# A change to a kernel

A Trainium2 kernel in raw Bass. Each change is traced through the code before it is run; then its result is given, and at the end why.

## The kernel

This version passes the check below.

~~~python
from contextlib import ExitStack
import numpy as np
import concourse.bass as bass
from concourse import mybir
F32 = mybir.dt.float32
F32R = mybir.dt.float32r
I32 = mybir.dt.int32
ALU = mybir.AluOpType
ACT = mybir.ActivationFunctionType
SUMMED = (2, 10, 15, 16, 21, 25)
P = 128
D = 128
QUAD = 32
GROUP = 4
TILE = 128
HALVES = 2
STEP = TILE * HALVES
SLOTS = 2
AHEAD = 3
PARTS = 2
def dlrm_kernel(nc, ins, out):
    n_samples, n_tables = ins["ids"].shape
    feats = n_tables + 1
    cols = feats - 1
    n_pairs = feats * cols // 2
    steps = n_samples // STEP
    turns = (steps - 2) // SLOTS
    tables = [ins[f"tbl_{t}"] for t in range(n_tables)]
    hid1, hid2 = ins["W_top2"].shape
    m1, m2 = hid1 // P, hid2 // P
    summed = list(SUMMED)
    K = len(summed)
    rows_p = 125
    chunks = [tables[t].shape[0] // rows_p for t in summed]
    assert all(tables[t].shape[0] == rows_p * c for t, c in zip(summed, chunks))
    chunk_at = [sum(chunks[:j]) for j in range(K)]
    max_chunks = max(chunks)
    gathered = [t for t in range(n_tables) if t not in summed]
    NG = len(gathered)
    rows = [(0, 0)] + [(1 + i, 1 + t) for i, t in enumerate(gathered)]
    batches = []
    for place, feat in rows:
        if batches and len(batches[-1]) < 4 and batches[-1][-1][1] == feat - 1:
            batches[-1].append((place, feat))
        else:
            batches.append([(place, feat)])
    NB = len(batches)
    gathers_of = [sum(place > 0 for place, _ in b) for b in batches]
    batches_of = [(NB + 1) // 2, NB // 2]
    tables_of = [(K + 1) // 2, K // 2]
    GPT = 8
    NGR = TILE // GROUP // GPT
    MLP_USES = [m1 // 2 + m2 // 2 + 1, m1 // 2 + m2 // 2]
    base_of = [sum(cols - e for e in range(f)) for f in range(cols)]
    ZC = 4
    native = ZC * (P // QUAD)
    folded = cols - native
    fold_at = [((native - 1 - i) // 4, QUAD * ((native - 1 - i) % 4), folded - i) for i in range(folded)]
    assert all(n <= native - i for i, (_, _, n) in enumerate(fold_at))
    PAIRS_DONE = 16 * folded
    with ExitStack() as ctx:
        def sb(name, shape, dt=F32):
            return ctx.enter_context(nc.sbuf_tensor(name, shape, dt))
        def ps(name, shape):
            return ctx.enter_context(nc.psum_tensor(name, shape, F32))
        def sem(name):
            return ctx.enter_context(nc.semaphore(name))
        def sems(name, n):
            return [sem(f"{name}{i}") for i in range(n)]
        ident = sb("ident", [P, P])
        row_number = {c: sb(f"row_number{c}", [rows_p, c]) for c in sorted(set(chunks))}
        w1_parts = [sb(f"w1_part{q}", [P, ZC + 1, hid1], F32R) for q in range(PARTS)]
        w2_parts = [sb(f"w2_part{q}", [P, m1, hid2], F32R) for q in range(PARTS)]
        w_parts = [w1_parts, w2_parts]
        w3 = sb("w3", [P, m2])
        b1 = sb("b1", [P, m1])
        b2 = sb("b2", [P, m2])
        parts = [sb(f"parts{q}", [rows_p, sum(chunks), D], F32R) for q in range(PARTS)]
        ids = [sb(f"ids{s}", [P, HALVES, n_tables], I32) for s in range(SLOTS)]
        ids_wide = sb("ids_wide", [P, K, STEP], I32)
        rows_in = [sb(f"rows_in{s}", [P, 1 + NG, D]) for s in range(HALVES)]
        onehot = [sb(f"onehot{q}", [rows_p, max_chunks, STEP], F32R) for q in range(AHEAD)]
        XT = sb("XT", [P, STEP, QUAD])
        dense_T = [sb(f"dense_T{s}", [P, STEP]) for s in range(SLOTS)]
        z = sb("z", [P, ZC, STEP])
        z_parts = [sb(f"z_part{q}", [P, ZC + 1, STEP], F32R) for q in range(PARTS)]
        h1_parts = [sb(f"h1_part{q}", [P, m1, STEP], F32R) for q in range(PARTS)]
        short = sb("short", [P, folded, STEP])
        h1 = sb("h1", [P, m1, STEP])
        w1_dense_again = h1[:, :, :].rearrange("p m b -> p (m b)")[:, 0:hid1]
        assert folded * STEP == (ZC + 1) * hid1 and ZC * STEP == m1 * hid2
        w_stage = [short[:, :, :].rearrange("p f b -> p (f b)").rearrange("p (c n) -> p c n", n=hid1),
                   z[:, :, :].rearrange("p c b -> p (c b)").rearrange("p (c n) -> p c n", n=hid2)]
        h2 = h1[:, 0:m2, :]
        y = [short[QUAD:QUAD + 1, s, :] for s in range(SLOTS)]
        turned = [ps(f"turned{q}", [P, 4, TILE]) for q in range(2)]
        grams = [ps(f"grams{q}", [P, GPT, P]) for q in range(2)]
        sums = [ps(f"sums{q}", [P, STEP]) for q in range(2)]
        ident_made = sem("ident_made")
        rows_numbered = sem("rows_numbered")
        weights_in = sem("weights_in")
        tables_in = sems("tables_in", K)
        high_cut = sem("high_cut")
        low_cut = sem("low_cut")
        w1_cleared = sem("w1_cleared")
        weights_high = sem("weights_high")
        weights_cut = sem("weights_cut")
        z_high = sem("z_high")
        z_cut = sem("z_cut")
        h1_cut = sem("h1_cut")
        dense_merged = sem("dense_merged")
        pad_set = sem("pad_set")
        ids_in = sems("ids_in", SLOTS)
        ids_wide_in = sem("ids_wide_in")
        dense_in = sems("dense_in", HALVES)
        rows_gathered = [sems(f"rows_gathered{k}_", NB) for k in range(HALVES)]
        rows_free = sems("rows_free", HALVES)
        gather_go = sem("gather_go")
        load_go = sem("load_go")
        onehot_made = sem("onehot_made")
        summed_up = sems("summed_up", 2)
        sums_out = sems("sums_out", 2)
        tiles_turned = sems("tiles_turned", 2)
        turned_out = sems("turned_out", 2)
        dots_summed = sems("dots_summed", 2)
        dots_out = sems("dots_out", 2)
        pairs_moved = sem("pairs_moved")
        y_stored = sems("y_stored", SLOTS)
        WEIGHT_LOADS = cols + 6
        block = ctx.enter_context(nc.Block())
        def stage_of(j):
            room = XT[:, :, :].rearrange("p b f -> p (b f)")
            return room[0:rows_p, chunk_at[j] * D:(chunk_at[j] + chunks[j]) * D]
        def part_of(part, j):
            return parts[part][:, chunk_at[j]:chunk_at[j] + chunks[j], :].rearrange("p c d -> p (c d)")
        ONEHOTS = [("onehot", j, j % 2) for j in range(K)]
        LAYERS = ([("layer1", m, m % 2) for m in range(m1)] + [("layer2", m, m % 2) for m in range(m2)]
                  + [("layer3", 0, 0)])
        def uses(items, q, upto=None):
            names = [item[:2] for item in items]
            end = names.index(upto) if upto else len(items)
            return sum(item[2] == q for item in items[:end])
        def use_number(step, what, i, q):
            if isinstance(step, int) and step == 0:
                return uses(ONEHOTS, q, (what, i))
            after = isinstance(step, int) and step == steps
            return (uses(ONEHOTS, q) + uses(ONEHOTS + LAYERS, q) * (step - 1)
                    + uses(LAYERS if after else ONEHOTS + LAYERS, q, (what, i)))
        def wait(eng, semaphore, value):
            if not (isinstance(value, int) and value == 0):
                eng.wait_ge(semaphore, value)
        def wait_past(eng, semaphore, value):
            wait(eng, semaphore, max(value, 0) if isinstance(value, int) else value)
        def all_steps(eng, body):
            body(0, 0, 0)
            with eng.Fori(0, turns) as r:
                body(r * SLOTS + 1, r, 1)
                body(r * SLOTS + 2, r + 1, 0)
            body(steps - 1, turns, 1)
        @block.sync
        def _(sp):
            def load_ids(step, s):
                sp.dma_start(ids[s][:, :, :],
                             ins["ids"][bass.ds(step * STEP, STEP), :].rearrange("(h p) f -> p h f", p=P)
                             ).then_inc(ids_in[s], 16)
            def load_dense(step, h):
                if not (isinstance(step, int) and step == 0):
                    sp.wait_ge(rows_free[h], step)
                    sp.sem_inc(load_go, 1)
                sp.dma_start(rows_in[h][:, 0, :],
                             ins["r_dense_features"][bass.ds(step * STEP + h * TILE, TILE), :]
                             ).then_inc(dense_in[h], 16)
            def load_ids_wide(step):
                ids_of = ins["ids_summed"][:, bass.ds(step * STEP, STEP)]
                sp.dma_start(ids_wide[:, :, :], ids_of.rearrange("(o k) b -> o k b", o=1)
                             .broadcast_to([P, K, STEP])).then_inc(ids_wide_in, 16)
            load_ids(0, 0)
            load_ids_wide(0)
            for j in range(K):
                sp.dma_start(stage_of(j), tables[summed[j]].rearrange("(p c) d -> p (c d)", p=rows_p)
                             ).then_inc(tables_in[j], 16)
            for h in range(HALVES):
                load_dense(0, h)
            load_ids(1, 1)
            sp.wait_ge(w1_cleared, 1)
            for f in range(cols):
                c, at, n = (f // 4, QUAD * (f % 4) + f + 1, cols - f) if f < native else fold_at[f - native]
                sp.dma_start(w_stage[0][at:at + n, c, :],
                             ins["W_top1"][D + base_of[f]:D + base_of[f] + n, :]).then_inc(weights_in, 16)
            sp.dma_start(w_stage[0][:, ZC, :], ins["W_top1"][0:D, :]).then_inc(weights_in, 16)
            sp.dma_start(w1_dense_again, ins["W_top1"][D + n_pairs:, :]).then_inc(weights_in, 16)
            sp.dma_start(w_stage[1], ins["W_top2"].rearrange("(c p) n -> p c n", p=P)).then_inc(weights_in, 16)
            with nc.allow_non_contiguous_dma(reason="896 single numbers, once"):
                sp.dma_start(w3[:, :], ins["W_top3"].rearrange("(c p) o -> p (c o)", p=P)).then_inc(weights_in, 16)
                sp.dma_start(b1[:, :], ins["b_top1"].rearrange("(c p) -> p c", p=P)).then_inc(weights_in, 16)
                sp.dma_start(b2[:, :], ins["b_top2"].rearrange("(c p) -> p c", p=P)).then_inc(weights_in, 16)
            def body(step, s, rows_ahead=True, ids_ahead=True):
                if rows_ahead:
                    sp.wait_ge(onehot_made, K * (step + 1))
                    sp.sem_inc(load_go, 1)
                    load_ids_wide(step + 1)
                    load_dense(step + 1, 0)
                    load_dense(step + 1, 1)
                if ids_ahead:
                    load_ids(step + SLOTS, s)
                if not (isinstance(step, int) and step == 0):
                    store_y(step - 1, 1 - s)
                for q in range(2):
                    sp.wait_ge(dots_out[q], HALVES * NGR * (step + 1))
                for i, (c, at, n) in enumerate(fold_at):
                    g = native + i + 1
                    sp.dma_start(z[at:at + n, c, :], short[g:g + n, i, :]).then_inc(pairs_moved, 16)
            def store_y(step, s):
                sp.wait_ge(sums_out[0], use_number(step + 1, "layer3", 0, 0) + 1)
                sp.sem_inc(load_go, 1)
                sp.dma_start(out[bass.ds(step * STEP, STEP), :].rearrange("b o -> o b"), y[s]
                             ).then_inc(y_stored[s], 16)
            body(0, 0)
            with sp.Fori(0, turns - 1) as r:
                body(r * SLOTS + 1, 1)
                body(r * SLOTS + 2, 0)
            body(steps - 3, 1)
            body(steps - 2, 0, ids_ahead=False)
            body(steps - 1, 1, rows_ahead=False, ids_ahead=False)
            store_y(steps - 1, 1)
            for s in range(SLOTS):
                sp.wait_ge(y_stored[s], 16 * (turns + 1))
        @block.gpsimd
        def _(pool):
            def gather(step, s, h):
                if not (isinstance(step, int) and step == 0):
                    pool.wait_ge(rows_free[h], step)
                    pool.sem_inc(gather_go, 1)
                for i, b in enumerate(batches):
                    for place, feat in b:
                        if place:
                            t = feat - 1
                            pool.indirect_dma_start(
                                out=rows_in[h][:, place, :], out_offset=None, in_=tables[t],
                                in_offset=bass.IndirectOffsetOnAxis(ap=ids[s][:, h, t:t + 1], axis=0)
                            ).then_inc(rows_gathered[h][i], 16)
            nc.gpsimd.memset(ident[:, :], 0.0).then_inc(ident_made, 1)
            for n, col in row_number.items():
                nc.gpsimd.iota(col[:, :], [[1, n]], base=0, channel_multiplier=n,
                               allow_small_or_imprecise_dtypes=True).then_inc(rows_numbered, 1)
            pool.wait_ge(ident_made, 1)
            nc.gpsimd.affine_select(out=ident[:, :], in_=ident[:, :], compare_op=ALU.not_equal, fill=1.0,
                                    base=0, pattern=[[-1, P]], channel_multiplier=1).then_inc(ident_made, 1)
            def gather_turn(r):
                for s in range(SLOTS):
                    pool.wait_ge(ids_in[s], 16 * (r + 1))
                    pool.sem_inc(gather_go, 1)
                    for h in range(HALVES):
                        gather(r * SLOTS + s, s, h)
            gather_turn(0)
            with pool.Fori(1, turns + 1) as r:
                gather_turn(r)
        def copy_turned(eng, copy, q, step, s, h, i):
            if i < NB:
                b = batches[i]
                eng.wait_ge(tiles_turned[q], batches_of[q] * (step * HALVES + h) + i // 2 + 1)
                half = slice(h * TILE, (h + 1) * TILE)
                if i == 0:
                    copy(dense_T[s][:, half], turned[q][:, 0, :])
                f = b[0][1]
                copy(XT[:, half, f:f + len(b)],
                     turned[q][:, 0:len(b), :].rearrange("p f b -> p b f")).then_inc(turned_out[q], 1)
        def copy_dots(eng, copy, q, step, h, tiles=range(NGR)):
            for i in tiles:
                eng.wait_ge(dots_summed[i % 2], NGR // 2 * (step * HALVES + h) + i // 2 + 1)
                for j in (2 * q, 2 * q + 1):
                    at = h * TILE + i * GPT * GROUP + j
                    samples = slice(at, at + (GPT - 1) * GROUP + 1, GROUP)
                    block_of = grams[i % 2][QUAD * j:QUAD * j + feats, :, j * cols:(j + 1) * cols]
                    for quad in range(4):
                        copy(z[QUAD * quad:QUAD * quad + feats, :, samples],
                             block_of[:, :, quad:native:4].rearrange("p t f -> p f t"))
                    last = copy(short[0:feats, :, samples], block_of[:, :, native:].rearrange("p t f -> p f t"))
                last.then_inc(dots_out[q], 1)
        @block.scalar
        def _(act):
            def copy(o, i):
                return nc.scalar.copy(o, i)
            for j in range(K):
                act.wait_ge(tables_in[j], 16)
                nc.scalar.copy(part_of(0, j), stage_of(j)).then_inc(high_cut, 1)
            def copy_onehot(step, j):
                act.wait_ge(summed_up[j % 2], use_number(step, "onehot", j, j % 2) + 1)
                copy(XT[:, :, 1 + summed[j]], sums[j % 2][:, :]).then_inc(sums_out[j % 2], 1)
            def cut_weights_high():
                act.wait_ge(weights_in, 16 * WEIGHT_LOADS)
                act.wait_ge(dense_merged, 1)
                for stage, (high, _) in zip(w_stage, w_parts):
                    nc.scalar.copy(high[:, :, :], stage).then_inc(weights_high, 1)
            def cut_z_high(step, s):
                act.wait_ge(pairs_moved, PAIRS_DONE * step)
                nc.scalar.copy(z_parts[0][:, 0:ZC, :], z[:, :, :])
                nc.scalar.copy(z_parts[0][:, ZC, :], dense_T[s][:, :]).then_inc(z_high, 1)
            def layer(step, what, to, b, n):
                for m in range(0, n, 2):
                    act.wait_ge(summed_up[0], use_number(step, what, m, 0) + 1)
                    for h in to:
                        last = nc.scalar.activation(h[:, m, :], sums[0][:, :], ACT.Relu, bias=b[:, m:m + 1])
                    last.then_inc(sums_out[0], 1)
            def layer3(step, r, s):
                act.wait_ge(summed_up[0], use_number(step, "layer3", 0, 0) + 1)
                wait(act, y_stored[s], 16 * r)
                copy(y[s], sums[0][0:1, :]).then_inc(sums_out[0], 1)
            def body(step, r, s):
                behind = not (isinstance(step, int) and step == 0)
                if not behind:
                    act.wait_ge(low_cut, K)
                    for j in range(K):
                        copy_onehot(step, j)
                for k in range(3):
                    copy_turned(act, copy, 0, step, s, 0, 2 * k)
                    if behind:
                        copy_onehot(step, k)
                if not behind:
                    cut_weights_high()
                else:
                    for j in range(3, K):
                        copy_onehot(step, j)
                        if j == 3:
                            cut_z_high(step, 1 - s)
                    layer(step, "layer1", (h1_parts[0], h1), b1, m1)
                if not behind:
                    act.wait_ge(pad_set, 2)
                copy_dots(act, copy, 0, step, 0)
                copy_turned(act, copy, 0, step, s, 1, 0)
                if behind:
                    layer(step, "layer2", (h2,), b2, m2)
                copy_turned(act, copy, 0, step, s, 1, 2)
                copy_turned(act, copy, 0, step, s, 1, 4)
                if behind:
                    layer3(step, r - (1 - s), 1 - s)
                copy_dots(act, copy, 0, step, 1)
            all_steps(act, body)
            cut_z_high(steps, 1)
            layer(steps, "layer1", (h1_parts[0], h1), b1, m1)
            layer(steps, "layer2", (h2,), b2, m2)
            layer3(steps, turns, 1)
        @block.vector
        def _(dve):
            def copy(o, i):
                return nc.vector.tensor_copy(o, i)
            def make_onehot(step, j):
                if j % K == 0:
                    dve.wait_ge(ids_wide_in, 16 * (step + 1 + j // K))
                if j >= AHEAD:
                    former = j - AHEAD
                    dve.wait_ge(summed_up[former % 2], use_number(step, "onehot", former, former % 2) + 1)
                t = j % K
                col = row_number[chunks[t]]
                for c in range(chunks[t]):
                    last = nc.vector.tensor_scalar(onehot[j % AHEAD][:, c, :], ids_wide[0:rows_p, t, :],
                                                   col[:, c:c + 1], None, ALU.is_equal)
                last.then_inc(onehot_made, 1)
            nc.vector.memset(w_stage[0][:, 0:ZC, :], 0.0).then_inc(w1_cleared, 1)
            dve.wait_ge(rows_numbered, len(row_number))
            for j in range(AHEAD):
                make_onehot(0, j)
            for j in range(K):
                dve.wait_ge(high_cut, j + 1)
                nc.vector.tensor_tensor(part_of(1, j), stage_of(j), part_of(0, j).bitcast(F32), ALU.subtract
                                        ).then_inc(low_cut, 1)
            dve.wait_ge(low_cut, K)
            nc.vector.memset(XT[:, :, feats:], 0.0).then_inc(pad_set, 1)
            def cut_z_low(step, s):
                dve.wait_ge(z_high, step)
                nc.vector.tensor_tensor(z_parts[1][:, 0:ZC, :], z[:, :, :],
                                        z_parts[0][:, 0:ZC, :].bitcast(F32), ALU.subtract)
                nc.vector.tensor_tensor(z_parts[1][:, ZC, :], dense_T[s][:, :],
                                        z_parts[0][:, ZC, :].bitcast(F32), ALU.subtract).then_inc(z_cut, 1)
            def relu(step, what, m, b, to):
                dve.wait_ge(summed_up[1], use_number(step, what, m, 1) + 1)
                for h in to:
                    last = nc.vector.tensor_scalar(h[:, m, :], sums[1][:, :], b[:, m:m + 1], 0.0,
                                                   ALU.add, ALU.max)
                last.then_inc(sums_out[1], 1)
            def layer1(step):
                for m in range(m1):
                    if m % 2:
                        relu(step, "layer1", m, b1, (h1_parts[0], h1))
                    dve.wait_ge(sums_out[m % 2], use_number(step, "layer1", m, m % 2) + 1)
                    nc.vector.tensor_tensor(h1_parts[1][:, m, :], h1[:, m, :],
                                            h1_parts[0][:, m, :].bitcast(F32), ALU.subtract
                                            ).then_inc(h1_cut, 1)
            def layer2(step):
                for m in range(1, m2, 2):
                    relu(step, "layer2", m, b2, (h2,))
            def cut_weights_low():
                dve.wait_ge(weights_in, 16 * WEIGHT_LOADS)
                nc.vector.tensor_tensor(w_stage[0][:, ZC, :], w_stage[0][:, ZC, :], w1_dense_again, ALU.add
                                        ).then_inc(dense_merged, 1)
                for i, (stage, (_, low)) in enumerate(zip(w_stage, w_parts)):
                    dve.wait_ge(weights_high, i + 1)
                    high = w_parts[i][0]
                    nc.vector.tensor_tensor(low[:, :, :], stage, high[:, :, :].bitcast(F32), ALU.subtract
                                            ).then_inc(weights_cut, 1)
                dve.wait_ge(weights_cut, 2)
                nc.vector.memset(z[:, :, :], 0.0).then_inc(pad_set, 1)
            def body(step, r, s, ahead=True):
                behind = not (isinstance(step, int) and step == 0)
                if not behind:
                    for j in range(AHEAD, K):
                        make_onehot(step, j)
                for k in range(3):
                    copy_turned(dve, copy, 1, step, s, 0, 2 * k + 1)
                    if behind and AHEAD + k < K:
                        make_onehot(step, AHEAD + k)
                if not behind:
                    cut_weights_low()
                else:
                    cut_z_low(step, 1 - s)
                if ahead:
                    for j in range(K, K + AHEAD - 1):
                        make_onehot(step, j)
                if behind:
                    layer1(step)
                else:
                    dve.wait_ge(pad_set, 2)
                copy_dots(dve, copy, 1, step, 0, range(2))
                if ahead:
                    make_onehot(step, K + AHEAD - 1)
                copy_dots(dve, copy, 1, step, 0, range(2, NGR))
                copy_turned(dve, copy, 1, step, s, 1, 1)
                copy_turned(dve, copy, 1, step, s, 1, 3)
                if behind:
                    layer2(step)
                copy_turned(dve, copy, 1, step, s, 1, 5)
                copy_dots(dve, copy, 1, step, 1)
            body(0, 0, 0)
            with dve.Fori(0, turns) as r:
                body(r * SLOTS + 1, r, 1)
                body(r * SLOTS + 2, r + 1, 0)
            body(steps - 1, turns, 1, ahead=False)
            cut_z_low(steps, 1)
            layer1(steps)
            layer2(steps)
        @block.tensor
        def _(pe):
            def onehot_sums(step, j, frees=False):
                q = j % 2
                if isinstance(step, int) and step == 0:
                    pe.wait_ge(low_cut, j + 1)
                pe.wait_ge(onehot_made, K * step + j + 1)
                wait(pe, sums_out[q], use_number(step, "onehot", j, q))
                for c in range(chunks[j]):
                    for part in range(PARTS):
                        if frees and (c, part) == (0, 1):
                            last.then_inc(rows_free[0], 1)
                        last = nc.tensor.matmul(sums[q][:, :], parts[part][:, chunk_at[j] + c, :],
                                                onehot[j % AHEAD][:, c, :], start=(c == 0 and part == 0),
                                                stop=(c == chunks[j] - 1 and part == PARTS - 1))
                last.then_inc(summed_up[q], 1)
            def transposes(step, h, i):
                if i == 0:
                    pe.wait_ge(dense_in[h], 16 * (step + 1))
                if i < NB:
                    pe.wait_ge(rows_gathered[h][i], 16 * gathers_of[i] * (step + 1))
                if i < NB:
                    q = i % 2
                    wait(pe, turned_out[q], batches_of[q] * (step * HALVES + h) + i // 2)
                    for n, (place, _) in enumerate(batches[i]):
                        last = nc.tensor.transpose(turned[q][:, n, :], rows_in[h][:, place, :], ident[:, :])
                    last.then_inc(tiles_turned[q], 1)
            def dot_products(step, h, frees):
                for q in range(2):
                    pe.wait_ge(turned_out[q], batches_of[q] * (step * HALVES + h + 1))
                    if h == 0:
                        last_table = max(j for j in range(K) if j % 2 == q)
                        pe.wait_ge(sums_out[q], use_number(step, "onehot", last_table, q) + 1)
                for i in range(NGR):
                    q = i % 2
                    for reader in range(2):
                        wait_past(pe, dots_out[reader], NGR * (step * HALVES + h) + i - 1)
                    for t in range(GPT):
                        b0 = h * TILE + (i * GPT + t) * GROUP
                        four = XT[:, b0:b0 + GROUP, :]
                        last = nc.tensor.matmul(grams[q][:, t, 0:GROUP * cols].rearrange("p (b f) -> p b f", f=cols),
                                                four.rearrange("p b f -> p (b f)"), four[:, :, 0:cols], start=True, stop=True)
                        if i == t == 0 and frees:
                            last.then_inc(rows_free[h], 1)
                    last.then_inc(dots_summed[q], 1)
            PASSES = ((0, 0), (1, 0), (0, 1))
            def layer1(step):
                pe.wait_ge(z_cut, step)
                for m in range(m1):
                    q = m % 2
                    pe.wait_ge(sums_out[q], use_number(step, "layer1", m, q))
                    for c in range(ZC + 1):
                        for i, (w, x) in enumerate(PASSES):
                            last = nc.tensor.matmul(sums[q][:, :], w1_parts[w][:, c, m * P:(m + 1) * P],
                                                    z_parts[x][:, c, :], start=(c == i == 0),
                                                    stop=(c == ZC and i == len(PASSES) - 1))
                    last.then_inc(summed_up[q], 1)
            def layer2(step, m):
                if m == 0:
                    pe.wait_ge(h1_cut, m1 * step)
                q = m % 2
                pe.wait_ge(sums_out[q], use_number(step, "layer2", m, q))
                for c in range(m1):
                    for i, (w, x) in enumerate(PASSES):
                        last = nc.tensor.matmul(sums[q][:, :], w2_parts[w][:, c, m * P:(m + 1) * P],
                                                h1_parts[x][:, c, :], start=(c == i == 0),
                                                stop=(c == m1 - 1 and i == len(PASSES) - 1))
                last.then_inc(summed_up[q], 1)
            def layer3(step, frees=False):
                for q in range(2):
                    pe.wait_ge(sums_out[q], use_number(step, "layer2", m2 - 2 + q, q) + 1)
                pe.wait_ge(sums_out[0], use_number(step, "layer3", 0, 0))
                for c in range(m2):
                    last = nc.tensor.matmul(sums[0][0:1, :], w3[:, c:c + 1], h2[:, c, :],
                                            start=(c == 0), stop=(c == m2 - 1))
                    if c == 0 and frees:
                        last.then_inc(rows_free[1], 1)
                last.then_inc(summed_up[0], 1)
            pe.wait_ge(ident_made, 2)
            def body(step, r, s):
                behind = not (isinstance(step, int) and step == 0)
                if not behind:
                    for j in range(K):
                        onehot_sums(step, j)
                    pe.wait_ge(pad_set, 1)
                for k in range(3):
                    transposes(step, 0, 2 * k)
                    transposes(step, 0, 2 * k + 1)
                    if behind:
                        onehot_sums(step, k, frees=(k == 2))
                if behind:
                    for j in range(3, K):
                        onehot_sums(step, j)
                if behind:
                    layer1(step)
                dot_products(step, 0, not behind)
                for k in range(3):
                    transposes(step, 1, 2 * k)
                    transposes(step, 1, 2 * k + 1)
                    if behind and k < m2:
                        layer2(step, k)
                if behind:
                    layer3(step, frees=True)
                else:
                    pe.wait_ge(weights_cut, 2)
                dot_products(step, 1, not behind)
            all_steps(pe, body)
            layer1(steps)
            layer2(steps, 0)
            layer2(steps, 1)
            layer3(steps)
def kernel(**inputs):
    import concourse.bacc as bacc
    from concourse.bass_utils import run_bass_kernel_spmd
    nc = bacc.Bacc("TRN2", target_bir_lowering=False, num_devices=1)
    given = dict(inputs, ids_summed=np.asarray(inputs["ids"]).T[list(SUMMED)])
    arrays, ins = {}, {}
    for name, value in given.items():
        a = np.ascontiguousarray(value)
        arrays[f"in_{name}"] = a
        ins[name] = nc.dram_tensor(f"in_{name}", a.shape, mybir.dt.from_np(a.dtype), kind="ExternalInput").ap()
    n = arrays["in_ids"].shape[0]
    out = nc.dram_tensor("out_y", (n, 1), F32, kind="ExternalOutput").ap()
    dlrm_kernel(nc, ins, out)
    return run_bass_kernel_spmd(nc, [arrays], core_ids=[0]).results[0]["out_y"]
~~~

## The check

Each version is built for the chip and then run in the instruction-level simulator with its race detector on. The run must end, and the outputs must be finite and agree with the reference within bounds. A version can fail by a data race, a semaphore race, a deadlock, NaN or inf, wrong values, a read of memory that it has not written, or a refusal by the build. The simulator fills memory that was never written with NaN and refuses most reads of bytes that still belong to an earlier tile. The race detector takes semaphore waits and drains, with what follows from them, as order. Queue order serves between TensorE's matmuls and transposes, except in the row-tile case below; on another engine it does not order a compute instruction's write after an earlier compute instruction's read, whatever the distance. It also counts as data races, when nothing orders them, two engines on one PSUM bank and 32-partition quadrant, reads included; two matmuls from different row tiles of one tiling mode into one bank and quadrant; and two Pool instructions in which different Q7 cores both read or both write the same 16 partitions, the cores being counted from each operand's start partition. A wait on an engine's compute instruction covers its earlier compute instructions. Most reads of SBUF or PSUM bytes last written under another tensor's name are refused, padding included.

## Change 1, to the kernel above

~~~diff
--- before.py
+++ after.py
@@ -7,7 +7,7 @@
 I32 = mybir.dt.int32
 ALU = mybir.AluOpType
 ACT = mybir.ActivationFunctionType
-SUMMED = (2, 10, 15, 16, 21, 25)
+SUMMED = (24, 2, 10, 15, 16, 21, 25)
 P = 128
 D = 128
 QUAD = 32
@@ -34,7 +34,6 @@
     chunks = [tables[t].shape[0] // rows_p for t in summed]
     assert all(tables[t].shape[0] == rows_p * c for t, c in zip(summed, chunks))
     chunk_at = [sum(chunks[:j]) for j in range(K)]
-    max_chunks = max(chunks)
     gathered = [t for t in range(n_tables) if t not in summed]
     NG = len(gathered)
     rows = [(0, 0)] + [(1 + i, 1 + t) for i, t in enumerate(gathered)]
@@ -47,10 +46,8 @@
     NB = len(batches)
     gathers_of = [sum(place > 0 for place, _ in b) for b in batches]
     batches_of = [(NB + 1) // 2, NB // 2]
-    tables_of = [(K + 1) // 2, K // 2]
     GPT = 8
     NGR = TILE // GROUP // GPT
-    MLP_USES = [m1 // 2 + m2 // 2 + 1, m1 // 2 + m2 // 2]
     base_of = [sum(cols - e for e in range(f)) for f in range(cols)]
     ZC = 4
     native = ZC * (P // QUAD)
@@ -77,21 +74,22 @@
         b2 = sb("b2", [P, m2])
         parts = [sb(f"parts{q}", [rows_p, sum(chunks), D], F32R) for q in range(PARTS)]
         ids = [sb(f"ids{s}", [P, HALVES, n_tables], I32) for s in range(SLOTS)]
-        ids_wide = sb("ids_wide", [P, K, STEP], I32)
+        ids_wide = sb("ids_wide", [P, K - 1, STEP], I32)
         rows_in = [sb(f"rows_in{s}", [P, 1 + NG, D]) for s in range(HALVES)]
-        onehot = [sb(f"onehot{q}", [rows_p, max_chunks, STEP], F32R) for q in range(AHEAD)]
+        onehot = [sb(f"onehot{q}", [rows_p, max(chunks[q::AHEAD]), STEP], F32R) for q in range(AHEAD)]
         XT = sb("XT", [P, STEP, QUAD])
         dense_T = [sb(f"dense_T{s}", [P, STEP]) for s in range(SLOTS)]
         z = sb("z", [P, ZC, STEP])
         z_parts = [sb(f"z_part{q}", [P, ZC + 1, STEP], F32R) for q in range(PARTS)]
         h1_parts = [sb(f"h1_part{q}", [P, m1, STEP], F32R) for q in range(PARTS)]
         short = sb("short", [P, folded, STEP])
-        h1 = sb("h1", [P, m1, STEP])
+        h1 = sb("h1", [P, 2, STEP])
         w1_dense_again = h1[:, :, :].rearrange("p m b -> p (m b)")[:, 0:hid1]
         assert folded * STEP == (ZC + 1) * hid1 and ZC * STEP == m1 * hid2
         w_stage = [short[:, :, :].rearrange("p f b -> p (f b)").rearrange("p (c n) -> p c n", n=hid1),
                    z[:, :, :].rearrange("p c b -> p (c b)").rearrange("p (c n) -> p c n", n=hid2)]
-        h2 = h1[:, 0:m2, :]
+        assert m2 == 2
+        h2 = h1
         y = [short[QUAD:QUAD + 1, s, :] for s in range(SLOTS)]
         turned = [ps(f"turned{q}", [P, 4, TILE]) for q in range(2)]
         grams = [ps(f"grams{q}", [P, GPT, P]) for q in range(2)]
@@ -111,7 +109,7 @@
         dense_merged = sem("dense_merged")
         pad_set = sem("pad_set")
         ids_in = sems("ids_in", SLOTS)
-        ids_wide_in = sem("ids_wide_in")
+        ids_wide_in = sems("ids_wide_in", 2)
         dense_in = sems("dense_in", HALVES)
         rows_gathered = [sems(f"rows_gathered{k}_", NB) for k in range(HALVES)]
         rows_free = sems("rows_free", HALVES)
@@ -170,18 +168,21 @@
                 sp.dma_start(rows_in[h][:, 0, :],
                              ins["r_dense_features"][bass.ds(step * STEP + h * TILE, TILE), :]
                              ).then_inc(dense_in[h], 16)
-            def load_ids_wide(step):
-                ids_of = ins["ids_summed"][:, bass.ds(step * STEP, STEP)]
-                sp.dma_start(ids_wide[:, :, :], ids_of.rearrange("(o k) b -> o k b", o=1)
-                             .broadcast_to([P, K, STEP])).then_inc(ids_wide_in, 16)
+            def load_ids_wide(step, last):
+                of, n = (slice(K - 1, K), 1) if last else (slice(0, K - 1), K - 1)
+                sp.dma_start(ids_wide[:, 0:n, :],
+                             ins["ids_summed"][of, bass.ds(step * STEP, STEP)].rearrange("(o k) b -> o k b", o=1)
+                             .broadcast_to([P, n, STEP])).then_inc(ids_wide_in[last], 16)
             load_ids(0, 0)
-            load_ids_wide(0)
+            load_ids_wide(0, 0)
             for j in range(K):
                 sp.dma_start(stage_of(j), tables[summed[j]].rearrange("(p c) d -> p (c d)", p=rows_p)
                              ).then_inc(tables_in[j], 16)
             for h in range(HALVES):
                 load_dense(0, h)
             load_ids(1, 1)
+            sp.wait_ge(onehot_made, 1)
+            load_ids_wide(0, 1)
             sp.wait_ge(w1_cleared, 1)
             for f in range(cols):
                 c, at, n = (f // 4, QUAD * (f % 4) + f + 1, cols - f) if f < native else fold_at[f - native]
@@ -198,8 +199,11 @@
                 if rows_ahead:
                     sp.wait_ge(onehot_made, K * (step + 1))
                     sp.sem_inc(load_go, 1)
-                    load_ids_wide(step + 1)
+                    load_ids_wide(step + 1, 0)
                     load_dense(step + 1, 0)
+                    sp.wait_ge(onehot_made, K * (step + 1) + 1)
+                    sp.sem_inc(load_go, 1)
+                    load_ids_wide(step + 1, 1)
                     load_dense(step + 1, 1)
                 if ids_ahead:
                     load_ids(step + SLOTS, s)
@@ -297,11 +301,14 @@
                 nc.scalar.copy(z_parts[0][:, 0:ZC, :], z[:, :, :])
                 nc.scalar.copy(z_parts[0][:, ZC, :], dense_T[s][:, :]).then_inc(z_high, 1)
             def layer(step, what, to, b, n):
-                for m in range(0, n, 2):
-                    act.wait_ge(summed_up[0], use_number(step, what, m, 0) + 1)
+                for m in range(n):
+                    q = m % 2
+                    act.wait_ge(summed_up[q], use_number(step, what, m, q) + 1)
+                    if what == "layer1" and m >= 2:
+                        act.wait_ge(h1_cut, m1 * (step - 1) + m - 1)
                     for h in to:
-                        last = nc.scalar.activation(h[:, m, :], sums[0][:, :], ACT.Relu, bias=b[:, m:m + 1])
-                    last.then_inc(sums_out[0], 1)
+                        last = nc.scalar.activation(h[:, m if h is h1_parts[0] else m % 2, :], sums[q][:, :], ACT.Relu, bias=b[:, m:m + 1])
+                    last.then_inc(sums_out[q], 1)
             def layer3(step, r, s):
                 act.wait_ge(summed_up[0], use_number(step, "layer3", 0, 0) + 1)
                 wait(act, y_stored[s], 16 * r)
@@ -312,21 +319,22 @@
                     act.wait_ge(low_cut, K)
                     for j in range(K):
                         copy_onehot(step, j)
+                else:
+                    for j in range(K - 3):
+                        copy_onehot(step, j)
                 for k in range(3):
                     copy_turned(act, copy, 0, step, s, 0, 2 * k)
                     if behind:
-                        copy_onehot(step, k)
-                if not behind:
+                        copy_onehot(step, K - 3 + k)
+                if behind:
+                    cut_z_high(step, 1 - s)
+                    act.wait_ge(z_cut, step)
+                else:
                     cut_weights_high()
-                else:
-                    for j in range(3, K):
-                        copy_onehot(step, j)
-                        if j == 3:
-                            cut_z_high(step, 1 - s)
-                    layer(step, "layer1", (h1_parts[0], h1), b1, m1)
-                if not behind:
                     act.wait_ge(pad_set, 2)
                 copy_dots(act, copy, 0, step, 0)
+                if behind:
+                    layer(step, "layer1", (h1_parts[0], h1), b1, m1)
                 copy_turned(act, copy, 0, step, s, 1, 0)
                 if behind:
                     layer(step, "layer2", (h2,), b2, m2)
@@ -345,15 +353,15 @@
             def copy(o, i):
                 return nc.vector.tensor_copy(o, i)
             def make_onehot(step, j):
-                if j % K == 0:
-                    dve.wait_ge(ids_wide_in, 16 * (step + 1 + j // K))
+                t = j % K
+                if t in (0, K - 1):
+                    dve.wait_ge(ids_wide_in[t == K - 1], 16 * (step + 1 + j // K))
                 if j >= AHEAD:
-                    former = j - AHEAD
+                    former = t - AHEAD if t >= AHEAD else max(range(t, K, AHEAD))
                     dve.wait_ge(summed_up[former % 2], use_number(step, "onehot", former, former % 2) + 1)
-                t = j % K
                 col = row_number[chunks[t]]
                 for c in range(chunks[t]):
-                    last = nc.vector.tensor_scalar(onehot[j % AHEAD][:, c, :], ids_wide[0:rows_p, t, :],
+                    last = nc.vector.tensor_scalar(onehot[t % AHEAD][:, c, :], ids_wide[0:rows_p, t % (K - 1), :],
                                                    col[:, c:c + 1], None, ALU.is_equal)
                 last.then_inc(onehot_made, 1)
             nc.vector.memset(w_stage[0][:, 0:ZC, :], 0.0).then_inc(w1_cleared, 1)
@@ -372,23 +380,11 @@
                                         z_parts[0][:, 0:ZC, :].bitcast(F32), ALU.subtract)
                 nc.vector.tensor_tensor(z_parts[1][:, ZC, :], dense_T[s][:, :],
                                         z_parts[0][:, ZC, :].bitcast(F32), ALU.subtract).then_inc(z_cut, 1)
-            def relu(step, what, m, b, to):
-                dve.wait_ge(summed_up[1], use_number(step, what, m, 1) + 1)
-                for h in to:
-                    last = nc.vector.tensor_scalar(h[:, m, :], sums[1][:, :], b[:, m:m + 1], 0.0,
-                                                   ALU.add, ALU.max)
-                last.then_inc(sums_out[1], 1)
-            def layer1(step):
-                for m in range(m1):
-                    if m % 2:
-                        relu(step, "layer1", m, b1, (h1_parts[0], h1))
-                    dve.wait_ge(sums_out[m % 2], use_number(step, "layer1", m, m % 2) + 1)
-                    nc.vector.tensor_tensor(h1_parts[1][:, m, :], h1[:, m, :],
-                                            h1_parts[0][:, m, :].bitcast(F32), ALU.subtract
-                                            ).then_inc(h1_cut, 1)
-            def layer2(step):
-                for m in range(1, m2, 2):
-                    relu(step, "layer2", m, b2, (h2,))
+            def cut_h1_low(step, m):
+                dve.wait_ge(sums_out[m % 2], use_number(step, "layer1", m, m % 2) + 1)
+                nc.vector.tensor_tensor(h1_parts[1][:, m, :], h1[:, m % 2, :],
+                                        h1_parts[0][:, m, :].bitcast(F32), ALU.subtract
+                                        ).then_inc(h1_cut, 1)
             def cut_weights_low():
                 dve.wait_ge(weights_in, 16 * WEIGHT_LOADS)
                 nc.vector.tensor_tensor(w_stage[0][:, ZC, :], w_stage[0][:, ZC, :], w1_dense_again, ALU.add
@@ -402,32 +398,28 @@
                 nc.vector.memset(z[:, :, :], 0.0).then_inc(pad_set, 1)
             def body(step, r, s, ahead=True):
                 behind = not (isinstance(step, int) and step == 0)
-                if not behind:
-                    for j in range(AHEAD, K):
-                        make_onehot(step, j)
+                for j in range(AHEAD, K - 1 if behind else K):
+                    make_onehot(step, j)
                 for k in range(3):
                     copy_turned(dve, copy, 1, step, s, 0, 2 * k + 1)
-                    if behind and AHEAD + k < K:
-                        make_onehot(step, AHEAD + k)
-                if not behind:
+                    if behind and k == 0:
+                        make_onehot(step, K - 1)
+                if behind:
+                    cut_z_low(step, 1 - s)
+                    dve.wait_ge(z_cut, step)
+                else:
                     cut_weights_low()
-                else:
-                    cut_z_low(step, 1 - s)
+                    dve.wait_ge(pad_set, 2)
+                copy_dots(dve, copy, 1, step, 0)
+                for m in range(m1):
+                    if ahead and m in (0, 2):
+                        make_onehot(step, K + m // 2)
+                    if behind:
+                        cut_h1_low(step, m)
+                copy_turned(dve, copy, 1, step, s, 1, 1)
                 if ahead:
-                    for j in range(K, K + AHEAD - 1):
-                        make_onehot(step, j)
-                if behind:
-                    layer1(step)
-                else:
-                    dve.wait_ge(pad_set, 2)
-                copy_dots(dve, copy, 1, step, 0, range(2))
-                if ahead:
-                    make_onehot(step, K + AHEAD - 1)
-                copy_dots(dve, copy, 1, step, 0, range(2, NGR))
-                copy_turned(dve, copy, 1, step, s, 1, 1)
+                    make_onehot(step, K + 2)
                 copy_turned(dve, copy, 1, step, s, 1, 3)
-                if behind:
-                    layer2(step)
                 copy_turned(dve, copy, 1, step, s, 1, 5)
                 copy_dots(dve, copy, 1, step, 1)
             body(0, 0, 0)
@@ -436,11 +428,11 @@
                 body(r * SLOTS + 2, r + 1, 0)
             body(steps - 1, turns, 1, ahead=False)
             cut_z_low(steps, 1)
-            layer1(steps)
-            layer2(steps)
+            for m in range(m1):
+                cut_h1_low(steps, m)
         @block.tensor
         def _(pe):
-            def onehot_sums(step, j, frees=False):
+            def onehot_sums(step, j):
                 q = j % 2
                 if isinstance(step, int) and step == 0:
                     pe.wait_ge(low_cut, j + 1)
@@ -448,8 +440,6 @@
                 wait(pe, sums_out[q], use_number(step, "onehot", j, q))
                 for c in range(chunks[j]):
                     for part in range(PARTS):
-                        if frees and (c, part) == (0, 1):
-                            last.then_inc(rows_free[0], 1)
                         last = nc.tensor.matmul(sums[q][:, :], parts[part][:, chunk_at[j] + c, :],
                                                 onehot[j % AHEAD][:, c, :], start=(c == 0 and part == 0),
                                                 stop=(c == chunks[j] - 1 and part == PARTS - 1))
@@ -465,7 +455,7 @@
                     for n, (place, _) in enumerate(batches[i]):
                         last = nc.tensor.transpose(turned[q][:, n, :], rows_in[h][:, place, :], ident[:, :])
                     last.then_inc(tiles_turned[q], 1)
-            def dot_products(step, h, frees):
+            def dot_products(step, h):
                 for q in range(2):
                     pe.wait_ge(turned_out[q], batches_of[q] * (step * HALVES + h + 1))
                     if h == 0:
@@ -480,7 +470,7 @@
                         four = XT[:, b0:b0 + GROUP, :]
                         last = nc.tensor.matmul(grams[q][:, t, 0:GROUP * cols].rearrange("p (b f) -> p b f", f=cols),
                                                 four.rearrange("p b f -> p (b f)"), four[:, :, 0:cols], start=True, stop=True)
-                        if i == t == 0 and frees:
+                        if i == t == 0:
                             last.then_inc(rows_free[h], 1)
                     last.then_inc(dots_summed[q], 1)
             PASSES = ((0, 0), (1, 0), (0, 1))
@@ -506,44 +496,37 @@
                                                 h1_parts[x][:, c, :], start=(c == i == 0),
                                                 stop=(c == m1 - 1 and i == len(PASSES) - 1))
                 last.then_inc(summed_up[q], 1)
-            def layer3(step, frees=False):
+            def layer3(step):
                 for q in range(2):
                     pe.wait_ge(sums_out[q], use_number(step, "layer2", m2 - 2 + q, q) + 1)
                 pe.wait_ge(sums_out[0], use_number(step, "layer3", 0, 0))
                 for c in range(m2):
                     last = nc.tensor.matmul(sums[0][0:1, :], w3[:, c:c + 1], h2[:, c, :],
                                             start=(c == 0), stop=(c == m2 - 1))
-                    if c == 0 and frees:
-                        last.then_inc(rows_free[1], 1)
                 last.then_inc(summed_up[0], 1)
             pe.wait_ge(ident_made, 2)
             def body(step, r, s):
                 behind = not (isinstance(step, int) and step == 0)
+                for j in range(K - 3 if behind else K):
+                    onehot_sums(step, j)
                 if not behind:
-                    for j in range(K):
-                        onehot_sums(step, j)
                     pe.wait_ge(pad_set, 1)
                 for k in range(3):
                     transposes(step, 0, 2 * k)
                     transposes(step, 0, 2 * k + 1)
                     if behind:
-                        onehot_sums(step, k, frees=(k == 2))
-                if behind:
-                    for j in range(3, K):
-                        onehot_sums(step, j)
+                        onehot_sums(step, K - 3 + k)
+                dot_products(step, 0)
                 if behind:
                     layer1(step)
-                dot_products(step, 0, not behind)
                 for k in range(3):
                     transposes(step, 1, 2 * k)
                     transposes(step, 1, 2 * k + 1)
                     if behind and k < m2:
                         layer2(step, k)
                 if behind:
-                    layer3(step, frees=True)
-                else:
-                    pe.wait_ge(weights_cut, 2)
-                dot_products(step, 1, not behind)
+                    layer3(step)
+                dot_products(step, 1)
             all_steps(pe, body)
             layer1(steps)
             layer2(steps, 0)
~~~

### Trace

1. Hunks in order.
- `SUMMED` gains table 24 at the front, so K goes from 6 to 7.
- `max_chunks`, `tables_of` and `MLP_USES` go.
- `ids_wide` has K-1 = 6 rows.
- `onehot[q]` is sized by `max(chunks[q::AHEAD])`.
- `h1` shrinks to two rows, and `h2 = h1`.
- `ids_wide_in` becomes two semaphores, and `load_ids_wide` splits into rows 0..5 and a last load into row 0.
- SP gains waits on `onehot_made`.
- ACT takes every layer evacuation, waits on `h1_cut` and `z_cut`, and runs `copy_dots` before layer1.
- DVE re-orders `make_onehot`, loses `relu`, and gains waits on `z_cut`.
- PE moves `rows_free` into `dot_products`, runs dots before layer1, and drops its `weights_cut` wait.

2. Shapes. The asserts give 10*256 = 5*hid1, so hid1 = 512, and 4*256 = 4*hid2, so hid2 = 256; m1 = 4 and m2 = 2. `w1_dense_again` needs 512 floats, and `h1` now holds 2*256 = 512, an exact fit. Gathered features are 0-2, 4-7, 8-10, 12-15, 18-21 and 23-24, so NB is 6, three batches per parity. Feature 25 is now written by `copy_onehot` at column `1 + summed[j]`. No XT column is left out.

3. Space. Leaving out `parts`, `onehot` and `row_number`, rows_in falls 1024 bytes, h1 falls 2048 and ids_wide stays at 6144. The parts grow by 1024 bytes per chunk of table 24. `stage_of` has room for 8192/128 = 64 chunks in XT. The table sizes are not printed, so neither sum can be formed; this stays an open risk.

4. Is a one-hot slot overwritten early? For t = 0 the next step's `former = ... max(range(t, K, AHEAD))` gives 6, for t = 1 it gives 4, for t = 2 it gives 5. Slots 0, 1, 2 serve {0,3,6}, {1,4}, {2,5}, so these are the last users. Tables 3..6 wait for 0..3 of the same step. PE indexes `onehot[j % AHEAD]`, the same slot, and the slot's chunk count covers its own tables.

5. Use numbers. Parity 0 has 4 one-hots and 4 layer uses, parity 1 has 3 and 3. In a step PE issues tables 0..3, then 4, 5, 6 between transposes, then layer1, layer2, layer3. ACT reads in that order and is now the only incrementer of `sums_out`. In step 0, table 6 is use 3, so DVE's wait is for 4. In step 1, table 0 is use 4 and layer1 m=0 is use 8. At `steps` only LAYERS are counted. All agree.

6. Does the row-0 reload of `ids_wide` race? Table 6 reads row `6 % 6 = 0`. The prologue's last load follows `sp.wait_ge(onehot_made, 1)`, after table 0 has read row 0. In the body, rows 0..5 reload after `K * (step + 1)`, when table 6 of this step is made, and row 0 again after one more, table 0 of step+1. DVE waits `ids_wide_in[0]` at t = 0 and `ids_wide_in[1]` at t = 6, each at 16*(step+1+j//K). The two loads count on separate semaphores and each load follows consumption of the former, so no partial DMA count can satisfy a wait, the hazard the Trainium skill's DMA page describes for two in-flight DMAs on one semaphore.

7. Can SP's new wait close a cycle? In body(step), SP waits for 7*(step+1), loads the ids, waits `rows_free[0]` >= step+1 (from `dot_products(step, 0)`), then 7*(step+1)+1. DVE makes that table after `copy_dots(step, 0)`, needing only the ids already loaded and table 6's sum, which PE finished before the dots. Then `rows_free[1]` needs `dot_products(step, 1)`, whose dense rows were loaded in body(step-1). ACT's layer3 in that path needs a y store two steps older, already issued. In step 0, DVE's table 6 needs the last load, issued before the weight loads. The last trip issues no load ahead, and DVE has `ahead=False`. It closes.

8. Order inside a step. ACT: tables 0..3, turned 0, table 4, turned 2, table 5, turned 4, table 6. DVE: tables 3, 4, 5 (sums 0, 1, 2 suffice), turned 1, table 6 (sum 3). PE's order feeds both. ACT then waits `z_cut`; DVE's `cut_z_low` needs only `z_high`, and that needs pairs SP moved in body(step-1). In h=1, `transposes(1,2)` needs `turned_out[0]` from batch 0, which ACT copies before layer2. ACT then waits for layer2 m=1, before which PE needs only batch 1's copy from DVE. No cycle.

9. Two-row `h1`. `act.wait_ge(h1_cut, m1 * (step - 1) + m - 1)`: at step 1, m=2 waits for 1 (m=0 cut), m=3 for 2. At step 2 the values are 5 and 6. Layer2 writes rows 0 and 1 after `summed_up`, and PE's layer2 waited `h1_cut, m1 * step`, so cuts 2 and 3 have read. Next step's m=0 follows ACT's own wait on layer3's sum, so PE has finished reading `h2`. DVE's h1_parts[1] write follows ACT's `sums_out`, after the previous layer2. Since DVE makes tables 7 and 8 among the cuts, those waits were checked: sums 6 and 4, both earlier than layer1.

10. `z`, `short` and `dense_T`. ACT writes z after `act.wait_ge(z_cut, step)`; that increment comes after `z_high`, so its own read, which queue order would not cover, is ordered too. DVE waits on its own `z_cut`. `short` was read by DMAs finished at `pairs_moved`. dense_T[s] is rewritten by ACT only after the previous step's `z_cut` wait.

11. XT. `copy_onehot` now comes first in a step, writing both halves. It waits for a one-hot sum issued after `dot_products(step-1, 1)`; the Trainium skill's TensorE page has matmuls complete in program order, so the old reads are done. Dots wait for tables 6 and 5 by parity.

12. `rows_free[h]` now rises on the first dot matmul of half h, after all six batches of transposes of that half, once per step; readers wait for `step`. `load_ids` follows `rows_free[1]`, so gathers have finished with ids[s].

13. The removed `pe.wait_ge(weights_cut, 2)`: layer1 at step 1 waits `z_cut`, and DVE passed `dve.wait_ge(weights_cut, 2)`, `weights_high` and `weights_in` before it. Weights and w3 are covered.

14. PSUM. DVE no longer reads `sums`; ACT reads sums[1] after `summed_up[1]`, and PE refills after `sums_out[1]`. Grams keep separate quadrants per reader.

15. Weighing: every traced order closes. The riskiest new access is ACT's reuse of the two-row `h1`, closed by the `h1_cut` wait; what remains is the space for table 24, whose size is not printed. The forecast is that the version will pass.

Verdict before the run: it passes the check (chance of passing: 84 in 100).

### Result

The version passed the check.

## Why change 1 passed

A near version failed with a data race:

~~~text
RaceCondition: Single-core race (core 0)
WRITE(z) without proper synchronization with prior op READ(z) which is DVE instruction #219, but this WRITE is only synchronized with DVE instructions through #218.
Prior Instruction I-1892 : DVE TensorTensor wait:S[z_high]>=R[DVE_tmp_1857] out=[dt.float32r@z_part1_set:[[1280, 128], [1, 1024]]] in=[dt.float32@z_set:[[1024, 128], [1, 1024]], dt.float32@z_part0_set:[[1280, 128], [1, 1024]]] op=AluOpType.subtract 
Current Instruction I-1899 : DVE TensorCopy wait:S[dots_summed0]>=R[DVE_tmp_1896] out=[dt.float32@z_set+2:[[1024, 27], [256, 4], [4, 8]]] in=[dt.float32@grams0_set+65588:[[1024, 27], [4, 4], [128, 8]]] 
~~~

From that version to this one:

~~~diff
--- before.py
+++ after.py
@@ -407,4 +407,5 @@
                 if behind:
                     cut_z_low(step, 1 - s)
+                    dve.wait_ge(z_cut, step)
                 else:
                     cut_weights_low()
~~~

The change moves `copy_dots(dve, copy, 1, step, 0)` ahead of layer 1. In the passing kernel, `layer1(step)` stood between `cut_z_low(step, 1 - s)` and the dot copies. Its waits on `summed_up[1]` and `sums_out` followed matmuls that begin after `pe.wait_ge(z_cut, step)`, so DVE's read of `z` was ordered before DVE overwrote `z`.

With dots first, `dots_summed` gives no such order, because the first-half dot matmuls do not wait on `z_cut`. The added `dve.wait_ge(z_cut, step)` restores it. `z_cut` is raised by the later of the two subtractions, and a wait on a compute instruction covers the engine's earlier compute instructions.

The near version lacks only that line. Its message names the pair: I-1892, the `TensorTensor` subtraction reading `z_set`, and I-1899, the `TensorCopy` from `grams0_set` into `z_set`. The write was ordered with DVE only through #218, while the read was #219. The deciding rule is the check's: off TensorE, queue order does not order a write after an earlier read. The Trainium skill reports stale same-engine reads after writes on VectorE, not this direction; a chip was not run.

ACT has the same move. `act.wait_ge(z_cut, step)` also covers its own read, since `z_cut` follows `z_high`, and covers DVE's read.

The trace in hindsight. The forecast was right. Step 10 decided it: "DVE waits on its own `z_cut`", with the ACT wait beside it. The recounted numbers hold: six batches, 1024 bytes per added chunk, slot users {0,3,6}, {1,4}, {2,5}, use values 4 and 8, and `h1_cut` values 1, 2, 5 and 6.

Step 15 ranked the two-row `h1` as the riskiest access; the near version shows that `z` was at least as exposed. Step 3 left the space open because table 24's size is not printed; the pass settles that it fits. Step 10 gave DVE's own wait only one sentence and did not say which earlier waits had protected `z`.

To carry over. When a block is moved ahead of work whose cross-engine waits incidentally ordered a buffer's read before its overwrite, check that the overwriting engine still waits on a semaphore raised by that read or by a later compute instruction of the reading engine, or on one that another engine raises after its own wait on such a semaphore, as `z_cut` follows `z_high`; when the same engine did the read, it still needs such a wait or an explicit drain.
